# Sync-queue schedule of the late constant loads, paced against the G0 patch gathers

A Trainium2 kernel in raw Bass, reviewed for correctness before it was run.

## The reference

~~~python
import numpy as np
import jax
import jax.numpy as jnp
def _softmax(x, axis=-1):
    return jax.nn.softmax(x, axis=axis)
def _gelu(x):
    return jax.nn.gelu(x, approximate=True)
def _silu(x):
    return jax.nn.silu(x)
def _sigmoid(x):
    return jax.nn.sigmoid(x)
def _layernorm(x, axis=-1, eps=1e-05):
    m = jnp.mean(x, axis=axis, keepdims=True)
    v = jnp.var(x, axis=axis, keepdims=True)
    return (x - m) / jnp.sqrt(v + eps)
def _scatter_add(tgt, idx, src, axis=0):
    return tgt.at[idx].add(src)
def _segment_sum(src, seg, n):
    return jax.ops.segment_sum(src, seg, n)
kernel_name = 'mk_vit_tower_d1_tok_img768_r4_f00210'
def setup_inputs(seed: int=0):
    np.random.seed(seed)
    _w = jnp.asarray
    def _rec_inputs():
        import jax
        import jax.numpy as jnp
        _rk = jax.random.key(seed)
        x = -0.000596345 + 1.00056 * jax.random.normal(jax.random.fold_in(_rk, 1), (16, 3, 64, 64), jnp.float32)
        return x
    x = _rec_inputs()
    def _L0_tok_setup():
        import jax, jax.numpy as jnp
        import numpy as np
        B = 16
        IMG = 64
        CH = 3
        EMBED = 64
        GP = 16
        PRE = [1, 2, 4]
        N_LEVELS = 3
        FUSED = EMBED * N_LEVELS
        def hilbert_flat_indices(n):
            t = np.arange(n * n, dtype=np.int64)
            x = np.zeros(n * n, dtype=np.int64)
            y = np.zeros(n * n, dtype=np.int64)
            s = 1
            while s < n:
                rx = 1 & t // 2
                ry = 1 & (t ^ rx)
                swap = ry == 0
                flip = swap & (rx == 1)
                x = np.where(flip, s - 1 - x, x)
                y = np.where(flip, s - 1 - y, y)
                x2 = np.where(swap, y, x)
                y2 = np.where(swap, x, y)
                x, y = (x2, y2)
                x = x + s * rx
                y = y + s * ry
                t = t // 4
                s *= 2
            return y * n + x
        def _level(x, idx, W, b, p, gp):
            Bsz, C, H, _ = x.shape
            h = H // p
            t = x.reshape(Bsz, C, h, p, h, p).transpose(0, 2, 4, 3, 5, 1).reshape(Bsz, h * h, p * p * C)
            t = t[:, idx]
            t = t.reshape(Bsz, h * h // gp, gp * p * p * C)
            return t @ W.T + b
        def _interp_linear(x, n_out):
            L = x.shape[1]
            pos = (jnp.arange(n_out, dtype=jnp.float32) + 0.5) * (L / n_out) - 0.5
            pos = jnp.clip(pos, 0.0, L - 1)
            i0 = jnp.floor(pos).astype(jnp.int32)
            i1 = jnp.minimum(i0 + 1, L - 1)
            w = (pos - i0).astype(x.dtype)
            return x[:, i0] * (1.0 - w)[None, :, None] + x[:, i1] * w[None, :, None]
        key = jax.random.key(seed)
        ks = jax.random.split(key, 9)
        inp = {'x': jax.random.normal(ks[0], (B, CH, IMG, IMG), jnp.float32)}
        for i, p in enumerate(PRE):
            din = CH * p * p * GP
            inp[f'W{i}'] = jax.random.normal(ks[1 + 2 * i], (EMBED, din), jnp.float32) * din ** (-0.5)
            inp[f'b{i}'] = jax.random.normal(ks[2 + 2 * i], (EMBED,), jnp.float32) * 0.02
        inp['Wf'] = jax.random.normal(ks[7], (FUSED, FUSED), jnp.float32) * FUSED ** (-0.5)
        inp['bf'] = jax.random.normal(ks[8], (FUSED,), jnp.float32) * 0.02
        for i, p in enumerate(PRE):
            inp[f'idx{i}'] = jnp.asarray(hilbert_flat_indices(IMG // p), jnp.int32)
        return inp
    _L0_tok_all = _L0_tok_setup()
    _L0_tok_in = {k: v for k, v in _L0_tok_all.items() if k in ('W0', 'b0', 'W1', 'b1', 'W2', 'b2', 'Wf', 'bf', 'idx0', 'idx1', 'idx2')}
    del _L0_tok_all
    def _L0_attn_setup():
        import jax, jax.numpy as jnp
        import numpy as np
        B, S, D, H = (8, 256, 192, 12)
        HS = D // H
        key = jax.random.key(seed)
        k1, k2, k3 = jax.random.split(key, 3)
        x = jax.random.normal(k1, (B, S, D), dtype=jnp.float32)
        W_attn = jax.random.normal(k2, (D, 3 * H * HS), dtype=jnp.float32) * 0.02
        b_attn = jnp.zeros((3 * H * HS,), dtype=jnp.float32)
        W_proj = jax.random.normal(k3, (H * HS, D), dtype=jnp.float32) * 0.02
        b_proj = jnp.zeros((D,), dtype=jnp.float32)
        return {'x': x, 'W_attn': W_attn, 'b_attn': b_attn, 'W_proj': W_proj, 'b_proj': b_proj}
    _L0_attn_all = _L0_attn_setup()
    _L0_attn_in = {k: v for k, v in _L0_attn_all.items() if k in ('W_attn', 'b_attn', 'W_proj', 'b_proj')}
    del _L0_attn_all
    def _L0_ffn_setup():
        import jax, jax.numpy as jnp
        import numpy as np
        DEPTH = 11
        def _fff_forward(inputs, weights_in, weights_out, depth=DEPTH):
            B, S, _ = inputs.shape
            n_nodes = weights_in.shape[0]
            max_index = n_nodes - 1
            all_logits = jnp.einsum('bsd,nd->bsn', inputs, weights_in)
            def step(prev_idx, _):
                sel = jnp.clip(prev_idx, 0, max_index)
                logits = jnp.take_along_axis(all_logits, sel[..., None], axis=-1)[..., 0]
                new_idx = jnp.clip(2 * sel + 1 + (logits > 0).astype(sel.dtype), 0, max_index)
                return (new_idx, (logits, new_idx))
            idx0 = jnp.zeros((B, S), dtype=jnp.int32)
            _, (logits_seq, idx_seq) = jax.lax.scan(step, idx0, None, length=depth - 1)
            logits = jnp.concatenate([jnp.zeros((1, B, S), all_logits.dtype), logits_seq], axis=0)
            node_idx = jnp.concatenate([idx0[None], idx_seq], axis=0)
            act = jax.nn.gelu(logits, approximate=False)
            onehot = jax.nn.one_hot(node_idx, n_nodes, dtype=act.dtype)
            coeff = jnp.einsum('dbs,dbsn->bsn', act, onehot)
            return jnp.einsum('bsn,nd->bsd', coeff, weights_out)
        key = jax.random.key(seed)
        k1, k2, k3 = jax.random.split(key, 3)
        B, S, D = (4, 1024, 192)
        n_nodes = 2 * DEPTH - 1
        return {'inputs': jax.random.normal(k1, (B, S, D), dtype=jnp.float32), 'weights_in': jax.random.normal(k2, (n_nodes, D), dtype=jnp.float32), 'weights_out': jax.random.normal(k3, (n_nodes, D), dtype=jnp.float32)}
    _L0_ffn_all = _L0_ffn_setup()
    _L0_ffn_in = {k: v for k, v in _L0_ffn_all.items() if k in ('weights_in', 'weights_out')}
    del _L0_ffn_all
    return {'x': x, 'L0_tok_W0': _L0_tok_in['W0'], 'L0_tok_b0': _L0_tok_in['b0'], 'L0_tok_W1': _L0_tok_in['W1'], 'L0_tok_b1': _L0_tok_in['b1'], 'L0_tok_W2': _L0_tok_in['W2'], 'L0_tok_b2': _L0_tok_in['b2'], 'L0_tok_Wf': _L0_tok_in['Wf'], 'L0_tok_bf': _L0_tok_in['bf'], 'L0_tok_idx0': _L0_tok_in['idx0'], 'L0_tok_idx1': _L0_tok_in['idx1'], 'L0_tok_idx2': _L0_tok_in['idx2'], 'L0_attn_W_attn': _L0_attn_in['W_attn'], 'L0_attn_b_attn': _L0_attn_in['b_attn'], 'L0_attn_W_proj': _L0_attn_in['W_proj'], 'L0_attn_b_proj': _L0_attn_in['b_proj'], 'L0_ffn_weights_in': _L0_ffn_in['weights_in'], 'L0_ffn_weights_out': _L0_ffn_in['weights_out']}
def reference(x, L0_tok_W0, L0_tok_b0, L0_tok_W1, L0_tok_b1, L0_tok_W2, L0_tok_b2, L0_tok_Wf, L0_tok_bf, L0_tok_idx0, L0_tok_idx1, L0_tok_idx2, L0_attn_W_attn, L0_attn_b_attn, L0_attn_W_proj, L0_attn_b_proj, L0_ffn_weights_in, L0_ffn_weights_out):
    import jax
    import jax.numpy as jnp
    def _L0_tok_ref(x, W0, b0, W1, b1, W2, b2, Wf, bf, idx0, idx1, idx2):
        import jax, jax.numpy as jnp
        import numpy as np
        B = 16
        IMG = 64
        CH = 3
        EMBED = 64
        GP = 16
        PRE = [1, 2, 4]
        N_LEVELS = 3
        FUSED = EMBED * N_LEVELS
        def hilbert_flat_indices(n):
            t = np.arange(n * n, dtype=np.int64)
            x = np.zeros(n * n, dtype=np.int64)
            y = np.zeros(n * n, dtype=np.int64)
            s = 1
            while s < n:
                rx = 1 & t // 2
                ry = 1 & (t ^ rx)
                swap = ry == 0
                flip = swap & (rx == 1)
                x = np.where(flip, s - 1 - x, x)
                y = np.where(flip, s - 1 - y, y)
                x2 = np.where(swap, y, x)
                y2 = np.where(swap, x, y)
                x, y = (x2, y2)
                x = x + s * rx
                y = y + s * ry
                t = t // 4
                s *= 2
            return y * n + x
        def _level(x, idx, W, b, p, gp):
            Bsz, C, H, _ = x.shape
            h = H // p
            t = x.reshape(Bsz, C, h, p, h, p).transpose(0, 2, 4, 3, 5, 1).reshape(Bsz, h * h, p * p * C)
            t = t[:, idx]
            t = t.reshape(Bsz, h * h // gp, gp * p * p * C)
            return t @ W.T + b
        def _interp_linear(x, n_out):
            L = x.shape[1]
            pos = (jnp.arange(n_out, dtype=jnp.float32) + 0.5) * (L / n_out) - 0.5
            pos = jnp.clip(pos, 0.0, L - 1)
            i0 = jnp.floor(pos).astype(jnp.int32)
            i1 = jnp.minimum(i0 + 1, L - 1)
            w = (pos - i0).astype(x.dtype)
            return x[:, i0] * (1.0 - w)[None, :, None] + x[:, i1] * w[None, :, None]
        Ws = [(idx0, W0, b0, PRE[0]), (idx1, W1, b1, PRE[1]), (idx2, W2, b2, PRE[2])]
        outs = [_level(x, idx, W, b, p, GP) for idx, W, b, p in Ws]
        n_tokens = outs[0].shape[1]
        outs = [outs[0]] + [_interp_linear(o, n_tokens) for o in outs[1:]]
        y = jnp.concatenate(outs, axis=-1)
        return y @ Wf.T + bf
    def _L0_attn_ref(x, W_attn, b_attn, W_proj, b_proj):
        import jax, jax.numpy as jnp
        import numpy as np
        B, S, D, H = (8, 256, 192, 12)
        HS = D // H
        b, s, d = x.shape
        qkv = (x @ W_attn + b_attn).reshape(b, s, 3, H, HS)
        q, k, v = (qkv[:, :, 0], qkv[:, :, 1], qkv[:, :, 2])
        scale = jnp.sqrt(jnp.asarray(HS, dtype=x.dtype))
        scores = jnp.einsum('bqhd,bkhd->bhqk', q, k) / scale
        causal = jnp.tril(jnp.ones((s, s), dtype=bool))
        scores = jnp.where(causal, scores, -jnp.inf)
        attn = jax.nn.softmax(scores, axis=-1)
        out = jnp.einsum('bhqk,bkhd->bqhd', attn, v).reshape(b, s, H * HS)
        return out @ W_proj + b_proj
    def _L0_ffn_ref(inputs, weights_in, weights_out):
        import jax, jax.numpy as jnp
        import numpy as np
        DEPTH = 11
        def _fff_forward(inputs, weights_in, weights_out, depth=DEPTH):
            B, S, _ = inputs.shape
            n_nodes = weights_in.shape[0]
            max_index = n_nodes - 1
            all_logits = jnp.einsum('bsd,nd->bsn', inputs, weights_in)
            def step(prev_idx, _):
                sel = jnp.clip(prev_idx, 0, max_index)
                logits = jnp.take_along_axis(all_logits, sel[..., None], axis=-1)[..., 0]
                new_idx = jnp.clip(2 * sel + 1 + (logits > 0).astype(sel.dtype), 0, max_index)
                return (new_idx, (logits, new_idx))
            idx0 = jnp.zeros((B, S), dtype=jnp.int32)
            _, (logits_seq, idx_seq) = jax.lax.scan(step, idx0, None, length=depth - 1)
            logits = jnp.concatenate([jnp.zeros((1, B, S), all_logits.dtype), logits_seq], axis=0)
            node_idx = jnp.concatenate([idx0[None], idx_seq], axis=0)
            act = jax.nn.gelu(logits, approximate=False)
            onehot = jax.nn.one_hot(node_idx, n_nodes, dtype=act.dtype)
            coeff = jnp.einsum('dbs,dbsn->bsn', act, onehot)
            return jnp.einsum('bsn,nd->bsd', coeff, weights_out)
        return _fff_forward(inputs, weights_in, weights_out)
    h = _L0_tok_ref(x, L0_tok_W0, L0_tok_b0, L0_tok_W1, L0_tok_b1, L0_tok_W2, L0_tok_b2, L0_tok_Wf, L0_tok_bf, L0_tok_idx0, L0_tok_idx1, L0_tok_idx2)
    h = h + _L0_attn_ref(_layernorm(h, axis=-1), L0_attn_W_attn, L0_attn_b_attn, L0_attn_W_proj, L0_attn_b_proj)
    h = h + _L0_ffn_ref(_layernorm(h, axis=-1), L0_ffn_weights_in, L0_ffn_weights_out)
    return h
_drawn_inputs = setup_inputs
def setup_inputs(seed=0):
    import zlib
    import numpy as np
    out = dict(_drawn_inputs(seed))
    spreads = {'L0_attn_b_attn': (0.0, 0.1), 'L0_attn_b_proj': (0.0, 0.1)}
    factors = {}
    for name, (base, spread) in spreads.items():
        noise = np.random.default_rng([zlib.crc32(name.encode()), seed]).standard_normal(out[name].shape)
        drawn = base * np.exp(spread * noise) if base else spread * noise
        out[name] = jnp.asarray(drawn.astype(out[name].dtype))
    for name, factor in factors.items():
        out[name] = (out[name] * factor).astype(out[name].dtype)
    return out
~~~

## The kernel before

This version passed the check below.

Parts that the change does not touch are left out, as marked.

~~~python
import concourse.bass as bass
from concourse import mybir
from contextlib import ExitStack
B, CH, IMG = 16, 3, 64
GP, EMB = 16, 64
D = 3 * EMB
S = IMG * IMG // GP
P = 128
TT = S // P
NT = B * TT
H, HS = 12, 16
HALF = D // 2
F0, F1, F2 = CH, 4 * CH, 16 * CH
T1, T2 = S // 4, S // 16
NODES = 21
NP = 32
QD = 4
BLOCKS = 2 * D // P
CHUNKS = (IMG // 2) ** 2 // P
OHRING = 3
NQ = NT // QD
XQ = 4
NH = NT // 2
KO = 6 * NODES
EPS = 1e-5
PARTS = 3
KQ = 6 * HS
KM = KQ + 2
G = 3
HG = H // G
SU = 9
VRING, RING = 4, 3
REST = D - P
SQ = 32
SCALE = 0.25
LOWEST = -3.0e38
ROUNDS = (slice(2, 3), slice(0, 2))
TERMS = (((0, 1, 2), (3, 4), (5,)), ((0, 3, 5), (1, 4), (2,)))
def after(engine, semaphore, count):
    if count > 0:
        engine.wait_ge(semaphore, count)
class Image:
    def __init__(self, pair, off):
        self.pair, self.off = pair, off
        number = off if isinstance(pair, int) else None
        self.first, self.second, self.late, self.last = number == 0, number == 1, number == B - 2, number == B - 1
    def __add__(self, n):
        return Image(self.pair, self.off + n)
    def __sub__(self, n):
        return Image(self.pair, self.off - n)
    def count(self, per, more=0):
        return self.pair * (2 * per) + (self.off * per + more)
def vit_tower_kernel(nc, x0, x1, x2, ix0, ix2, w0, w1t, w2t, wft, bcol, bf,
                     wa, bqk, bvc, wp, bp, wint, wext, sel, identf, identb, maskq, maskv, interp, onesk, ix1r, iota,
                     out):
    fp32, bf16, i32 = mybir.dt.float32, mybir.dt.bfloat16, mybir.dt.int32
    ALU = mybir.AluOpType
    ACT = mybir.ActivationFunctionType
    AX = mybir.AxisListType
    ctx = ExitStack()
    with ctx:
        def sb(name, shape, dt=fp32):
            return ctx.enter_context(nc.sbuf_tensor(name, shape, dt))
        def sem(name):
            return ctx.enter_context(nc.semaphore(name))
        ID = sb("ID", [P, P])
        CARRY = sb("CARRY", [1, 2])
        WARM = sb("WARM", [1, 2])
        IDB = sb("IDB", [P, P], bf16)
        MASKQ = sb("MASKQ", [P, 4, P], bf16)
        MASKV = sb("MASKV", [P, S], bf16)
        W0S = sb("W0S", [EMB, GP * F0])
        W1S = sb("W1S", [HALF, 2, EMB])
        W2S = sb("W2S", [2 * F2, GP // 2, EMB])
        WFS = sb("WFS", [P, 3, D])
        WQ = sb("WQ", [P, 2, 2 * P])
        WV = sb("WV", [P, 2, P + D])
        WP = sb("WP", [P, 3, D])
        WIN = sb("WIN", [HALF, 2, NP])
        SEL = sb("SEL", [KO, PARTS])
        W6 = sb("W6", [KO, D], bf16)
        BC = sb("BC", [P, 3])
        BFB = sb("BFB", [P, D])
        BQK = sb("BQK", [P, BLOCKS])
        BVC = sb("BVC", [P, 2])
        BP = sb("BP", [P, D])
        BPV = sb("BPV", [P, D])
        I0 = sb("I0", [P, TT * GP], i32)
        I2 = sb("I2", [P, 2], i32)
        C0 = sb("C0", [GP * F0, D])
        HT = sb("HT", [P, NT, D])
        ST = sb("ST", [P, NT, 6])
        MV = sb("MV", [P, NT, 2])
        VE = sb("VE", [P, NT])
        SD = sb("SD", [P, NT])
        RSTD = sb("RSTD", [P, NT])
        NMR = sb("NMR", [P, NT])
        XN = sb("XN", [P, TT, D])
        XNT = sb("XNT", [P, 2, S])
        PART = [sb(f"PART{i}", [P, BLOCKS, S], bf16) for i in range(2 * PARTS)]
        RES = sb("RES", [P, BLOCKS, S])
        QS = [sb(f"QS{i}", [KM, H, S], bf16) for i in range(RING)]
        KS = [sb(f"KS{i}", [KM, H, S], bf16) for i in range(RING)]
        VA = [sb(f"VA{i}", [P, TT, H, 32]) for i in range(VRING)]
        MX = sb("MX", [P, TT, H])
        MP = sb("MP", [P, G, TT, 2, HG], bf16)
        MT = sb("MT", [2 * HG, G, S], bf16)
        OB = sb("OB", [P, G, S // SQ, SQ])
        RC = sb("RC", [P, G, S // SQ])
        ON = sb("ON", [P, (S + P) // SQ, SQ])
        ONT = sb("ONT", [P, S + P])
        H2 = sb("H2", [P, TT, D])
        ST2 = sb("ST2", [P, TT, 6])
        with ExitStack() as early:
            tok = lambda name, shape, dt=fp32: early.enter_context(nc.sbuf_tensor(name, shape, dt))
            G0 = tok("G0", [P, TT, GP * F0, B])
            G1 = tok("G1", [P, GP // 2 * F1, B])
            G2 = tok("G2", [P, 2 * F2, B])
            G1T = tok("G1T", [HALF, 2, B, T1])
            G2T = tok("G2T", [2 * F2, GP // 2, B, T2])
            X1 = tok("X1", [P, CHUNKS, F1 * B])
            IR = tok("IR", [P, GP * T1], i32)
            IOTA = tok("IOTA", [P, CHUNKS])
            OH = [tok(f"OH{i}", [P, GP * T1]) for i in range(OHRING)]
            E1 = tok("E1", [P, B * T1])
            E2 = tok("E2", [P, B * T2])
            Z2 = tok("Z2", [P, 2, D])
            LHB = tok("LHB", [P, TT, P])
            LH = tok("LH", [P, NT, P])
            RH = tok("RH", [P, B, D])
        WEX, WR = H2[0:KO, 0, :], H2[0:KO, 1, :]
        WPART = ON[0:KO, :, :].rearrange("p t d -> p (t d)").bitcast(bf16)[:, 0:PARTS * D].rearrange("p (n d) -> p n d", n=PARTS)
        PT = sb("PT", [P, SU, 512])
        X2 = sb("X2", [P, XQ * QD, D])
        X2T = [sb(f"X2T{i}", [HALF, 2, QD * P]) for i in range(2)]
        JUNK = X2[:, :, :].rearrange("p t d -> p (t d)")
        LGT = sb("LGT", [P, P])
        LG = sb("LG", [P, NT, NP])
        GE = sb("GE", [P, NT, NODES])
        SG = sb("SG", [P, NT, NODES])
        NS = sb("NS", [P, NT, NODES])
        RE = sb("RE", [P, NT, 22])
        QQ = sb("QQ", [P, NT, 10])
        QE = sb("QE", [P, NT, 12])
        CO = sb("CO", [P, NT, NODES])
        CR = sb("CR", [P, NT, NODES])
        C6 = sb("C6", [P, NT, KO], bf16)
        COT = [sb(f"COT{i}", [KO, QD * P], bf16) for i in range(2)]
        BANK = [ctx.enter_context(nc.psum_tensor(f"bank{i}", [P, 512], fp32)) for i in range(8)]
        ld_first = sem("ld_first")
        ht_ps, ht_ok = sem("ht_ps"), sem("ht_ok")
        ld_idx, ld_const, ld_interp, ld_z2 = sem("ld_idx"), sem("ld_const"), sem("ld_interp"), sem("ld_z2")
        g2_in = sem("g2_in")
        pt_ps, lh_ok, lhb_ok, rhc_ok = sem("pt_ps"), sem("lh_ok"), sem("lhb_ok"), sem("rhc_ok")
        ld_w6, ld_late, carry_init = sem("ld_w6"), sem("ld_late"), sem("carry_init")
        ld_row, oh_ok, oh_ps = sem("ld_row"), sem("oh_ok"), sem("oh_ps")
        x1_in = [sem(f"x1_in{i}") for i in range(CHUNKS)]
        g1a_ok, g1d_ok = sem("g1a_ok"), sem("g1d_ok")
        g0_in = [sem(f"g0_in{t}") for t in range(TT)]
        pe_a, pe_d = sem("pe_a"), sem("pe_d")
        act_a, dve_d = sem("act_a"), sem("dve_d")
        va_init = sem("va_init")
        stat, var_ok, sd_ok, rstd_ok, nmr_ok = sem("stat"), sem("var_ok"), sem("sd_ok"), sem("rstd_ok"), sem("nmr_ok")
        xn_ok, xt_ps, xnt_ok, q_ps, p0_ok, r_ok, p1_ok, p2_ok = [
            sem(n) for n in ("xn_ok", "xt_ps", "xnt_ok", "q_ps", "p0_ok", "r_ok", "p1_ok", "p2_ok")]
        stacked = [[sem(f"stacked_{w}{i}") for i in range(2)] for w in "qk"]
        third_ps, v_ps, v_ok = sem("third_ps"), sem("v_ps"), sem("v_ok")
        s_ps, max_ok, mh_ok, mp_ok, mt_ps, mt_ok = [
            sem(n) for n in ("s_ps", "max_ok", "mh_ok", "mp_ok", "mt_ps", "mt_ok")]
        st_ps, exp_ok, av_ps, ot_ok, cut_ok, carried = [sem(n) for n in ("st_ps", "exp_ok", "av_ps", "ot_ok", "cut_ok", "carried")]
        m_in = [sem(f"m_in{g}") for g in range(G)]
        rc_ok, on_ok, ont_ok, pj_ps, h2_ok = [
            sem(n) for n in ("rc_ok", "on_ok", "ont_ok", "pj_ps", "h2_ok")]
        w6_ok, x2p_ok, lgt_ok, lt_ps, ch_ok, cr_ok, cm_ok, c6_ok = [
            sem(n) for n in ("w6_ok", "x2p_ok", "lgt_ok", "lt_ps", "ch_ok", "cr_ok", "cm_ok", "c6_ok")]
        st2_ok, mv2_ok = sem("st2_ok"), sem("mv2_ok")
        ld_ones = sem("ld_ones")
        bpv_ps, bpv_ok, hb_ok = sem("bpv_ps"), sem("bpv_ok"), sem("hb_ok")
        x2_ok, x2t_ps, x2t_ok, lg_ps, lg_ok, ge_ok, tree = [
            sem(n) for n in ("x2_ok", "x2t_ps", "x2t_ok", "lg_ps", "lg_ok", "ge_ok", "tree")]
        co_ok, cot_ps, cot_ok, o_ps, o_ok = [
            sem(n) for n in ("co_ok", "cot_ps", "cot_ok", "o_ps", "o_ok")]
        out_ok = sem("out_ok")
        N_FIRST, N_CONST, N_LATE = 9, 5, 7
        S_BANK = [0, 1]
        T_BANK = [2, 3]
        O_BANK = [4, 5]
        MA, MB = 6, 7
        M_BANK = [MA, MA, O_BANK[1]]
        W_BANK = [O_BANK[0], O_BANK[0], MB]
        OUT_BANK = [2, 3, 6, 7]
        L_BANK = [O_BANK[0], MB]
        PAIRS = B // 2
        ORDER = ((0, 0), (0, 1), (0, 2), (0, 3), (1, 0), (0, 4), (0, 5), (0, 6), (0, 7)) + tuple((1, q) for q in range(1, PAIRS))
        HEADS, SECOND, OTHERS = slice(0, 2 * TT), slice(2 * TT, 4 * TT), slice(4 * TT, NT)
        def parts(b):
            return PART[PARTS * (b.off % 2):PARTS * (b.off % 2 + 1)]
        def pair(k):
            return 2 * ((k + 1) % 2) if k else 0
        block = ctx.enter_context(nc.Block())
        @block.sync
        def _(sp):
            for t, src in ((I2, ix2), (I0, ix0)):
                sp.dma_start(t[:, :], src).then_inc(ld_idx, 16)
            sp.dma_start(IR[:, :], ix1r.rearrange("(a n) -> a n", a=1).broadcast_to([P, GP * T1])).then_inc(ld_row, 16)
            sp.dma_start(IOTA[:, :], iota).then_inc(ld_row, 16)
            for s in range(CHUNKS):
                sp.dma_start(X1[:, s, :], x1[s * P:(s + 1) * P, :]).then_inc(x1_in[s], 16)
            sp.dma_start(LHB[:, :, :].rearrange("k t n -> k (t n)"), interp).then_inc(ld_interp, 16)
            sp.wait_ge(g2_in, 32)
            sp.dma_start(WEX, wext).then_inc(ld_w6, 16)
            sp.dma_start(SEL[:, :], sel).then_inc(ld_w6, 16)
            sp.dma_start(BQK[:, :], bqk).then_inc(ld_const, 16)
            sp.dma_start(WQ[:, 0, :], wa[0:P, 0:2 * P]).then_inc(ld_const, 16)
            sp.dma_start(WQ[REST:P, 1, :], wa[P:D, 0:2 * P]).then_inc(ld_const, 16)
            sp.dma_start(WV[:, 0, :], wa[REST:D, 2 * P:]).then_inc(ld_const, 16)
            sp.dma_start(WV[0:REST, 1, :], wa[0:REST, 2 * P:]).then_inc(ld_const, 16)
            sp.wait_ge(act_a, 6)
            for b in range(B):
                r = (b % 8) * T2
                sp.dma_start(RH[GP * F0:GP * F0 + T2, b, :], Z2[r:r + T2, b // 8, :]).then_inc(ld_z2, 16)
            sp.dma_start(BVC[:, :], bvc).then_inc(ld_late, 16)
            sp.dma_start(BP[:, :], bp.rearrange("(a n) -> a n", a=1).broadcast_to([P, D])).then_inc(ld_late, 16)
            sp.dma_start(WP[:, :, :], wp.rearrange("(k p) n -> p k n", k=3)).then_inc(ld_late, 16)
            sp.dma_start(IDB[:, :], identb).then_inc(ld_late, 16)
            sp.dma_start(MASKQ[:, :, :], maskq.rearrange("q (a k) -> q a k", a=1).broadcast_to([P, 4, P])).then_inc(ld_late, 16)
            sp.dma_start(WIN[:, :, :], wint.rearrange("(k p) n -> p k n", k=2)).then_inc(ld_late, 16)
            sp.dma_start(MASKV[:, :], maskv).then_inc(ld_late, 16)
            for i in range(RING):
                sp.dma_start(KS[i][KQ:KM, :, :].rearrange("r h s -> r (h s)"), onesk).then_inc(ld_ones, 16)
            def stack(f, w, n):
                sp.wait_ge((p0_ok, p1_ok, p2_ok)[n], f.count(2, 2))
                dst = (QS, KS)[w][f.off % RING]
                for k in TERMS[w][n]:
                    sp.dma_start(dst[HS * k:HS * (k + 1), :, :].rearrange("r h s -> r (h s)"),
                                 parts(f)[n][EMB * w:EMB * (w + 1), :, :].rearrange("p m s -> p (m s)")).then_inc(stacked[w][f.off % 2], 16)
            def maxima(b, g):
                sp.wait_ge(mt_ok, b.count(G, g + 1))
                sp.dma_start(QS[b.off % RING][KQ:KM, HG * g:HG * (g + 1), :], MT[:, g, :]).then_inc(m_in[g], 16)
            first = Image(0, 0)
            stack(first, 0, 0)
            for part in range(1, PARTS):
                for w in range(2):
                    stack(first, w, part)
            for n in range(B):
                b, f = Image(0, n), Image(0, n + 1)
                if n + 1 < B:
                    if n > 1:
                        sp.wait_ge(st_ps, SU * (n - 1))
                    stack(f, 0, 0)
                    stack(f, 1, 1)
                    stack(f, 0, 1)
                maxima(b, 0)
                if n + 1 < B:
                    stack(f, 1, 0)
                    stack(f, 1, 2)
                maxima(b, 1)
                if n + 1 < B:
                    stack(f, 0, 2)
                maxima(b, 2)
            for k in range(NQ):
                sp.wait_ge(o_ok, 2 * k + 2)
                sp.dma_start(out[QD * k * P:QD * (k + 1) * P, :].rearrange("(t p) d -> p t d", p=P),
                             HT[:, QD * k:QD * (k + 1), :]).then_inc(out_ok, 16)
            sp.wait_ge(out_ok, 16 * NQ)
        @block.gpsimd
        def _(pool):
            pool.memset(CARRY[:, :], 0.0).then_inc(carry_init, 1)
            pool.memset(WARM[:, :], 1.0).then_inc(carry_init, 1)
            pool.wait_ge(carry_init, 2)
            pool.wait_ge(ld_idx, 32)
            for j in range(2):
                pool.indirect_dma_start(G2[:, F2 * j:F2 * (j + 1), :].rearrange("p f b -> p (f b)"), None, x2, bass.IndirectOffsetOnAxis(ap=I2[:, j:j + 1], axis=0)).then_inc(g2_in, 16)
            for t in range(TT):
                for g in range(GP):
                    j = t * GP + g
                    pool.indirect_dma_start(G0[:, t, F0 * g:F0 * (g + 1), :].rearrange("p f b -> p (f b)"), None, x0, bass.IndirectOffsetOnAxis(ap=I0[:, j:j + 1], axis=0)).then_inc(g0_in[t], 16)
            def low(b, w):
                pool.wait_ge(p1_ok, b.count(2, w + 1))
                pool.tensor_tensor(parts(b)[2][:, ROUNDS[w], :], RES[:, ROUNDS[w], :], parts(b)[1][:, ROUNDS[w], :], ALU.subtract).then_inc(p2_ok, 1)
            def biased(b):
                pool.wait_ge(xn_ok, b.count(1, 1))
                if b.first:
                    pool.wait_ge(bpv_ok, 1)
                hv = HT[:, TT * b.off:TT * (b.off + 1), :]
                pool.tensor_tensor(hv, hv, BPV[:, :].rearrange("p (a d) -> p a d", a=1).broadcast_to([P, TT, D]), ALU.add).then_inc(hb_ok, 1)
            def causal(b, g, own):
                n = 2 * g + own
                if not (b.first and n == 0):
                    pool.wait_ge(carried, b.count(6, n))
                pool.wait_ge(exp_ok, b.count(SU, 3 * g + 2 + own))
                pool.tensor_tensor(CARRY[:, 1:2], CARRY[:, 0:1], CARRY[:, 0:1], ALU.add).then_inc(carried, 1)
                for r in ([0, 1], [2])[own]:
                    n = 2 if r < 2 else 4
                    e = PT[:, 3 * g + r, :].rearrange("p (h q) -> p h q", h=n)[:, :, 0:P]
                    pool.affine_select(out=e, in_=e, compare_op=ALU.is_ge, fill=0.0, base=0,
                                       pattern=[[0, n], [1, P]], channel_multiplier=-1).then_inc(cut_ok, 1)
            def normalise(b):
                pool.wait_ge(rc_ok, b.count(1, 1))
                if not b.first:
                    pool.wait_ge(ont_ok, (b - 1).count(1, 1))
                wide = ON[:, 0:S // SQ, :].rearrange("p b (g d) -> p g b d", g=2)
                pool.tensor_tensor(wide, OB[:, 0:2, :, 0:HS], RC[:, 0:2, :].rearrange("p g (b a) -> p g b a", a=1).broadcast_to([P, 2, S // SQ, HS]),
                                   ALU.mult).then_inc(on_ok, 1)
                rest = ON[:, S // SQ:, :].rearrange("p b (t d) -> p t b d", t=TT)
                pool.tensor_tensor(rest, OB[:, 2, :, 0:HS].rearrange("p (t b) d -> p t b d", t=TT),
                                   RC[:, 2, :].rearrange("p (t b a) -> p t b a", t=TT, a=1).broadcast_to([P, TT, P // SQ, HS]), ALU.mult).then_inc(on_ok, 1)
            def step(b):
                f = b + 2
                biased(b)
                if not b.first:
                    causal(b - 1, 2, 0)
                    causal(b - 1, 2, 1)
                if f.off < B:
                    low(f, 0)
                causal(b, 0, 0)
                causal(b, 0, 1)
                if f.off < B:
                    low(f, 1)
                causal(b, 1, 0)
                causal(b, 1, 1)
                if not b.first:
                    normalise(b - 1)
            low(Image(0, 0), 0)
            low(Image(0, 1), 0)
            low(Image(0, 1), 1)
            for n in range(B):
                step(Image(0, n))
            causal(Image(0, B - 1), 2, 0)
            causal(Image(0, B - 1), 2, 1)
            for k in range(2, NQ):
                if k == 4:
                    normalise(Image(0, B - 1))
                pool.wait_ge(nmr_ok, 4 if k < NQ - 1 else 5)
                if k >= XQ:
                    pool.wait_ge(x2t_ps, k - XQ + 1)
                for j in range(QD * k + 2, QD * k + 4):
                    ins = nc.gpsimd.tensor_scalar(X2[:, j % (XQ * QD), :], HT[:, j, :], RSTD[:, j:j + 1], NMR[:, j:j + 1], ALU.mult, ALU.add)
                ins.then_inc(x2p_ok, 1)
            pool.wait_ge(ch_ok, 1)
            nc.gpsimd.tensor_tensor(CR[:, 0:NH, :], CO[:, 0:NH, :], C6[:, 0:NH, 0:NODES], ALU.subtract).then_inc(cr_ok, 1)
            pool.wait_ge(cm_ok, 1)
            nc.gpsimd.tensor_tensor(C6[:, 0:NH, 5 * NODES:], CR[:, 0:NH, :], C6[:, 0:NH, 3 * NODES:4 * NODES], ALU.subtract).then_inc(c6_ok, 1)
        @block.scalar
        def _(act):
            act.dma_start(ID[:, :], identf).then_inc(ld_first, 16)
            for h in range(2):
                act.dma_start(W2S[h * F2:(h + 1) * F2, :, :],
                             w2t[h * GP // 2 * F2:(h + 1) * GP // 2 * F2, :].rearrange("(g f) e -> f g e", g=GP // 2)).then_inc(ld_first, 16)
            for h in range(2):
                act.dma_start(WFS[h * EMB:(h + 1) * EMB, :, :], wft.rearrange("(l e) o -> e l o", l=3)).then_inc(ld_first, 16)
            act.dma_start(W0S[:, :], w0).then_inc(ld_first, 16)
            act.dma_start(BC[:, :], bcol).then_inc(ld_first, 16)
            act.dma_start(BFB[:, :], bf.rearrange("(a n) -> a n", a=1).broadcast_to([P, D])).then_inc(ld_first, 16)
            act.dma_start(W1S[:, :, :], w1t.rearrange("(g f) e -> f g e", g=2)).then_inc(ld_first, 16)
            act.wait_ge(carry_init, 2)
            nc.scalar.activation(WARM[:, 0:1], WARM[:, 1:2], ACT.Sqrt)
            lh = LH[:, :, :].rearrange("k (b t) n -> k b t n", t=TT)
            def filters(t):
                nc.scalar.copy(lh[:, :, t, :], LHB[:, t, :].rearrange("k (a n) -> k a n", a=1).broadcast_to([P, B, P])).then_inc(lhb_ok, 1)
            act.wait_ge(ld_interp, 16)
            filters(0)
            filters(1)
            act.wait_ge(ld_first, 16 * N_FIRST)
            for q in range(4):
                act.wait_ge(pe_a, q + 1)
                nc.scalar.copy(G2T[:, :, :, :].rearrange("f g b t -> f b g t")[:, 4 * q:4 * q + 4, :, :],
                               BANK[q][0:2 * F2, :].rearrange("f (b g t) -> f b g t", b=4, t=T2)).then_inc(act_a, 1)
            act.wait_ge(pe_a, 5)
            nc.scalar.activation(E2[:, :], BANK[0][:, 0:B * T2], ACT.Identity, bias=BC[:, 2:3]).then_inc(act_a, 1)
            act.wait_ge(pe_a, 6)
            nc.scalar.copy(Z2[:, :, :], BANK[1][:, 0:2 * D].rearrange("p (a d) -> p a d", a=2)).then_inc(act_a, 1)
            act.wait_ge(dve_d, 2)
            nc.scalar.copy(RH[0:GP * F0, :, :], C0[:, :].rearrange("p (a d) -> p a d", a=1).broadcast_to([GP * F0, B, D])).then_inc(rhc_ok, 1)
            def patches_t(t, q):
                act.wait_ge(pt_ps, 4 * t + q + 1)
                nc.scalar.copy(lh[0:GP * F0, 4 * q:4 * q + 4, t, :],
                               BANK[q % 2][0:GP * F0, :].rearrange("k (b n) -> k b n", b=4)).then_inc(lh_ok, 1)
            patches_t(0, 0)
            patches_t(0, 1)
            for j in (1, 3):
                act.wait_ge(oh_ps, CHUNKS)
                nc.scalar.copy(G1[:, 2 * F1 * j:2 * F1 * (j + 1), :].rearrange("p f b -> p (f b)"), BANK[4 + j][:, 0:2 * F1 * B]).then_inc(g1a_ok, 1)
            for n, q in enumerate((1, 3)):
                act.wait_ge(pe_a, 7 + n)
                nc.scalar.copy(G1T[:, :, 4 * q:4 * q + 4, :],
                               BANK[(2, 3, 0, 1)[q]][0:HALF, :].rearrange("p (b g t) -> p g b t", b=4, g=2)).then_inc(act_a, 1)
            for c in range(2):
                act.wait_ge(pe_a, 9 + c)
                nc.scalar.activation(E1[:, c * 512:(c + 1) * 512], BANK[2 + c][:, :], ACT.Identity, bias=BC[:, 1:2]).then_inc(act_a, 1)
            def tokens(t, q):
                n = ORDER.index((t, q))
                act.wait_ge(ht_ps, n + 1)
                nc.scalar.copy(HT[:, :, :].rearrange("p (b t) d -> p b t d", t=TT)[:, 2 * q:2 * q + 2, t, :],
                               BANK[2 + n % 2][:, 0:2 * D].rearrange("p (b d) -> p b d", b=2)).then_inc(ht_ok, 1)
            def deviations(round_, tiles):
                act.wait_ge(var_ok, round_)
                nc.scalar.activation(SD[:, tiles], VE[:, tiles], ACT.Sqrt).then_inc(sd_ok, 1)
            def front(b):
                act.wait_ge(xt_ps, b.count(1, 1))
                nc.scalar.copy(XNT[:, :, :], BANK[O_BANK[1]][:, :].rearrange("p (k s) -> p k s", k=2)).then_inc(xnt_ok, 1)
            def norm(b):
                act.wait_ge(nmr_ok, 2 if b.off < 4 else 3)
                act.wait_ge(xt_ps, b.count(1))
                for t in range(TT):
                    k = TT * b.off + t
                    ins = nc.scalar.activation(XN[:, t, :], HT[:, k, :], ACT.Identity, bias=NMR[:, k:k + 1], scale=RSTD[:, k:k + 1])
                ins.then_inc(xn_ok, 1)
            def values(b):
                act.wait_ge(v_ps, b.count(1, 1))
                if b.first:
                    act.wait_ge(va_init, 2 * VRING)
                if b.off >= VRING:
                    act.wait_ge(av_ps, (b - VRING + 1).count(3))
                nc.scalar.copy(VA[b.off % VRING][:, :, :, 0:HS], BANK[MA][:, 0:2 * D].rearrange("p (t h d) -> p t h d", t=TT, h=H)).then_inc(v_ok, 1)
            def first_part(b, w):
                act.wait_ge((third_ps, q_ps)[w], b.count(1, 1))
                if b.off >= 2 and w == 0:
                    for i in range(2):
                        act.wait_ge(stacked[i][b.off % 2], 6 * 16 * (b.off // 2))
                bank, blocks = (BANK[MB], (0, 1)) if w else (BANK[O_BANK[1]], (2,))
                for n, m in enumerate(blocks):
                    ins = nc.scalar.activation(parts(b)[0][:, m, :], bank[:, n * S:(n + 1) * S], ACT.Identity, bias=BQK[:, m:m + 1])
                ins.then_inc(p0_ok, 1)
            def middle(b, w):
                act.wait_ge(r_ok, b.count(2, w + 1))
                nc.scalar.copy(parts(b)[1][:, ROUNDS[w], :], RES[:, ROUNDS[w], :]).then_inc(p1_ok, 1)
            def exp(b, par, v):
# ... lines 429 to 545 left out
            def coefficient_parts(u):
                rows = slice(u * NH, (u + 1) * NH)
                act.wait_ge(co_ok, u + 1)
                nc.scalar.copy(C6[:, rows, 0:3 * NODES].rearrange("p t (a n) -> p t a n", a=3),
                               CO[:, rows, :].rearrange("p t (a n) -> p t a n", a=1).broadcast_to([P, NH, 3, NODES])).then_inc(ch_ok, 1)
                act.wait_ge(cr_ok, u + 1)
                nc.scalar.copy(C6[:, rows, 3 * NODES:5 * NODES].rearrange("p t (a n) -> p t a n", a=2),
                               CR[:, rows, :].rearrange("p t (a n) -> p t a n", a=1).broadcast_to([P, NH, 2, NODES])).then_inc(cm_ok, 1)
            def coefficients_t(k):
                act.wait_ge(cot_ps, k + 1)
# ... lines 556 to 586 left out
        def _(dve):
# ... lines 588 to 619 left out
            def sums(q):
                dve.wait_ge(pe_d, 5 + q)
                nc.vector.tensor_tensor(RH[T1:P, 2 * q:2 * q + 2, :], BANK[4 + q % 4][T1:P, 0:2 * D].rearrange("p (b d) -> p b d", b=2),
                                        BFB[T1:P, :].rearrange("p (a d) -> p a d", a=1).broadcast_to([T1, 2, D]), ALU.add).then_inc(dve_d, 1)
            done = [0]
            def statistics(t, q):
# ... lines 626 to 651 left out
            def row_max(b, par, u):
# ... lines 653 to 657 left out
                if g == 0:
                    if b.first and r == 0:
                        dve.wait_ge(ld_late, 16 * N_LATE)
                    t, keys, heads = (0, P, HG) if r == 0 else (1, S, 2)
                    for j in range(heads):
                        h = j if r == 0 else 2 * (r - 1) + j
                        n = (2 * r + j) * S if r else j * P
                        ins = nc.vector.tensor_tensor_reduce(JUNK[:, n:n + keys], bank[:, j * keys:(j + 1) * keys], MASKV[:, S - keys:S], 1.0, LOWEST,
                                                             ALU.add, ALU.max, MX[:, t, h:h + 1])
                    ins.then_inc(max_ok, 1)
# ... lines 668 to 791 left out
            dve.wait_ge(bpv_ps, 1)
            nc.vector.tensor_tensor(BPV[:, :], BANK[O_BANK[0]][:, 0:D], BP[:, :], ALU.add).then_inc(bpv_ok, 1)
            statistics(0, 4)
            statistics(0, 5)
# ... lines 796 to 898 left out
        def _(pe):
# ... lines 900 to 914 left out
            def patches_t(t, q):
                if q == 0:
                    pe.wait_ge(g0_in[t], 16 * GP)
                if t == 0 and q < 2:
                    pe.wait_ge(act_a, 5 + q)
# ... lines 920 to 956 left out
            ins.then_inc(pe_a, 1)
            nc.tensor.matmul(BANK[2][:, 0:D], BC[0:EMB, 0:1].broadcast_to([EMB, P]), WFS[0:EMB, 0, :], start=True, stop=True).then_inc(pe_d, 1)
            nc.tensor.matmul(BANK[3][0:GP * F0, 0:D], W0S[:, :], WFS[0:EMB, 0, :], start=True, stop=True).then_inc(pe_d, 1)
            pick(5)
# ... lines 961 to 1039 left out
            def project(b):
# ... lines 1041 to 1045 left out
                for t in range(TT):
                    nc.tensor.matmul(BANK[MA][:, t * D:(t + 1) * D], ONT[:, t * P:(t + 1) * P], WP[:, 0, :], start=t == 0, stop=False, skip_group_check=True)
                for t in range(TT):
                    ins = nc.tensor.matmul(BANK[MA][:, t * D:(t + 1) * D], ONT[:, S:S + P], WP[:, 1 + t, :], start=False, stop=True, skip_group_check=True)
                ins.then_inc(pj_ps, 1)
            def scores(b, par, u):
# ... lines 1052 to 1059 left out
                if r == 0:
# ... lines 1061 to 1063 left out
                    if g == 0:
                        ins.then_inc(s_ps, 1)
                        return
                    nc.tensor.matmul(bank[:, :], IDB[:, :], MASKQ[:, :, :].rearrange("p a k -> p (a k)"), start=False, stop=True).then_inc(s_ps, 1)
                else:
                    for j in range(2):
                        h = HG * g + 2 * (r - 1) + j
                        ins = nc.tensor.matmul(bank[:, j * S:(j + 1) * S], QS[b.off % RING][0:KQ, h, P:S], KS[b.off % RING][0:KQ, h, :], start=j == 0, stop=g == 0 and j == 1)
                    if g == 0:
                        ins.then_inc(s_ps, 1)
                        return
                    nc.tensor.matmul(bank[:, :].rearrange("p (h k) -> p h k", h=2)[:, :, P:S], IDB[:, :], MASKQ[:, 0:2, :],
                                     start=False, stop=True).then_inc(s_ps, 1)
            def max_t(b, g):
# ... lines 1078 to 1094 left out
                for t in range(TT):
                    ins = nc.tensor.transpose(BANK[M_BANK[g]][0:2 * HG, t * P // 2:(t + 1) * P // 2].bitcast(bf16),
                                              MP[:, g, t, :, :].rearrange("p a h -> p (a h)"), IDB[:, :])
                ins.then_inc(mt_ps, 1)
            def scores_t(b, par, v):
# ... lines 1100 to 1237 left out
            xn_t(first)
            pe.wait_ge(ld_late, 16 * N_LATE)
            nc.tensor.matmul(BANK[O_BANK[0]][:, 0:D], BVC[:, 0:1].broadcast_to([P, P]), WP[:, 0, :], start=True, stop=False)
            nc.tensor.matmul(BANK[O_BANK[0]][:, 0:D], BVC[:, 1:2].broadcast_to([P, P]), WP[:, 1, :], start=False, stop=True).then_inc(bpv_ps, 1)
            pe.wait_ge(ld_const, 16 * N_CONST)
            heads(first)
# ... lines 1244 to 1272 left out
            def logits(k):
# ... lines 1274 to 1278 left out
                for c in range(2):
                    for j in range(QD):
                        ins = nc.tensor.matmul(BANK[O_BANK[1]][NP * j:NP * (j + 1), 0:P], WIN[:, c, :], X2T[k % 2][:, c, j * P:(j + 1) * P],
                                               start=c == 0, stop=c == 1, skip_group_check=True)
                ins.then_inc(lg_ps, 1)
# ... lines 1284 to 1313 left out
            def coefficients_t(k):
# ... lines 1315 to 1319 left out
                for j in range(QD):
                    ins = nc.tensor.transpose(BANK[k % 2][0:KO, j * P // 2:(j + 1) * P // 2].bitcast(bf16), C6[:, QD * k + j, :], IDB[:, :])
                ins.then_inc(cot_ps, 1)
            def output(k):
# ... lines 1324 to 1352 left out
def kernel(x, L0_tok_W0, L0_tok_b0, L0_tok_W1, L0_tok_b1, L0_tok_W2, L0_tok_b2, L0_tok_Wf, L0_tok_bf,
# ... lines 1354 to 1382 left out
    arrays = {
# ... lines 1384 to 1389 left out
        "wa": np.concatenate([by_width(w_attn[:, :2 * D]), w_attn[:, 2 * D:]], 1), "bqk": by_width(b_attn[:2 * D]).reshape(BLOCKS, P).T,
        "bvc": np.stack([by_lane(b_attn[2 * D:], 0), by_lane(b_attn[2 * D:], 1)], 1),
        "wp": np.concatenate([by_lane(np.asarray(L0_attn_W_proj), n) for n in range(3)]), "bp": np.asarray(L0_attn_b_proj),
        "wint": np.concatenate([win, np.zeros((NP - NODES, D), np.float32)]).T,
        "wext": np.concatenate([wout] * 6),
        "sel": np.repeat(np.eye(PARTS, dtype=np.float32)[[0, 1, 2, 0, 1, 0]], NODES, 0),
        "identf": np.eye(P, dtype=np.float32), "identb": np.eye(P, dtype=np.float32).astype(bf16),
        "maskq": np.where(tri, np.float32(0), masked).astype(bf16),
        "maskv": np.concatenate([np.zeros((P, P), np.float32), np.where(tri, np.float32(0), masked)], 1).astype(bf16),
        "interp": np.concatenate([np.zeros((GP * F0, S), np.float32), _interp(T2), _interp(T1)]),
        "onesk": np.ones((2, H * S), np.float32).astype(bf16),
# ... lines 1401 to 1405 left out
    args = [nc.dram_tensor(n, a.shape, mybir.dt.from_np(a.dtype), kind="ExternalInput").ap() for n, a in arrays.items()]
    out = nc.dram_tensor("out", (B * S, D), mybir.dt.float32, kind="ExternalOutput").ap()
# ... lines 1408 to 1411 left out
~~~

## The change

The seven constants needed from the attention stage onward (BVC, BP, WP, IDB, MASKQ, WIN, MASKV) used to load only after the Z2 row copies, late enough to delay the first image. This version issues them earlier, while the tokeniser is still gathering patches. To keep them from crowding the gathers on the shared DMA engines, each load is released by the progress of the first G0 tile: one after two gathers, one after four, and so on to twelve, which releases the last two.

~~~diff
--- before.py
+++ after.py
@@ -214,19 +214,25 @@
             sp.dma_start(WQ[:, 0, :], wa[0:P, 0:2 * P]).then_inc(ld_const, 16)
             sp.dma_start(WQ[REST:P, 1, :], wa[P:D, 0:2 * P]).then_inc(ld_const, 16)
             sp.dma_start(WV[:, 0, :], wa[REST:D, 2 * P:]).then_inc(ld_const, 16)
             sp.dma_start(WV[0:REST, 1, :], wa[0:REST, 2 * P:]).then_inc(ld_const, 16)
+            sp.wait_ge(g0_in[0], 2 * 16)
+            sp.dma_start(BVC[:, :], bvc).then_inc(ld_late, 16)
+            sp.wait_ge(g0_in[0], 4 * 16)
+            sp.dma_start(BP[:, :], bp.rearrange("(a n) -> a n", a=1).broadcast_to([P, D])).then_inc(ld_late, 16)
+            sp.wait_ge(g0_in[0], 6 * 16)
+            sp.dma_start(WP[:, :, :], wp.rearrange("(k p) n -> p k n", k=3)).then_inc(ld_late, 16)
+            sp.wait_ge(g0_in[0], 8 * 16)
+            sp.dma_start(IDB[:, :], identb).then_inc(ld_late, 16)
+            sp.wait_ge(g0_in[0], 10 * 16)
+            sp.dma_start(MASKQ[:, :, :], maskq.rearrange("q (a k) -> q a k", a=1).broadcast_to([P, 4, P])).then_inc(ld_late, 16)
+            sp.wait_ge(g0_in[0], 12 * 16)
+            sp.dma_start(WIN[:, :, :], wint.rearrange("(k p) n -> p k n", k=2)).then_inc(ld_late, 16)
+            sp.dma_start(MASKV[:, :], maskv).then_inc(ld_late, 16)
             sp.wait_ge(act_a, 6)
             for b in range(B):
                 r = (b % 8) * T2
                 sp.dma_start(RH[GP * F0:GP * F0 + T2, b, :], Z2[r:r + T2, b // 8, :]).then_inc(ld_z2, 16)
-            sp.dma_start(BVC[:, :], bvc).then_inc(ld_late, 16)
-            sp.dma_start(BP[:, :], bp.rearrange("(a n) -> a n", a=1).broadcast_to([P, D])).then_inc(ld_late, 16)
-            sp.dma_start(WP[:, :, :], wp.rearrange("(k p) n -> p k n", k=3)).then_inc(ld_late, 16)
-            sp.dma_start(IDB[:, :], identb).then_inc(ld_late, 16)
-            sp.dma_start(MASKQ[:, :, :], maskq.rearrange("q (a k) -> q a k", a=1).broadcast_to([P, 4, P])).then_inc(ld_late, 16)
-            sp.dma_start(WIN[:, :, :], wint.rearrange("(k p) n -> p k n", k=2)).then_inc(ld_late, 16)
-            sp.dma_start(MASKV[:, :], maskv).then_inc(ld_late, 16)
             for i in range(RING):
                 sp.dma_start(KS[i][KQ:KM, :, :].rearrange("r h s -> r (h s)"), onesk).then_inc(ld_ones, 16)
             def stack(f, w, n):
                 sp.wait_ge((p0_ok, p1_ok, p2_ok)[n], f.count(2, 2))
~~~

## The check

The check is the build for the chip, then a run in the instruction-level simulator with its race detector on. The run must end, and the outputs must be finite and agree with the reference within bounds. The ways it can end:

A. it passes
B. a data race: two accesses to the same memory (SBUF, PSUM or DRAM) that nothing orders, a PSUM bank conflict among them
C. a semaphore race: a wait that different increments can meet, or an increment or clear that is not ordered with a wait and can change what the wait sees
D. deadlock or hang: instructions wait on each other for ever, whether the build finds the cycle, the simulator stops, or the run times out
E. NaN or inf turns up in an output or on the way
F. wrong values: finite, but they differ from the reference by more than the check allows
G. a read of memory that was never written or still holds another tile's data, or an access out of bounds
H. the build refuses the kernel: no space, an operand or instruction that the hardware rules do not allow, or a check of the builder such as low-precision accumulation
I. the chip stops the program with an error

## The review, before the run

**Destinations.** BVC, BP, WP, IDB, MASKQ, WIN and MASKV are allocated with `sb(...)` before `with ExitStack() as early`. They therefore share no bytes with G0, G1, OH, RH or the later PT and X2. The aliases in view (WEX and WR in H2, WPART in ON, JUNK in X2) touch none of them. Loading earlier overwrites nothing that the shown code uses.

**Readers.** There are still seven increments of `ld_late`, and `N_LATE` is 7. The shown consumers wait for the whole sum: `pe.wait_ge(ld_late, 16 * N_LATE)` before the BVC matmuls, and `dve.wait_ge(ld_late, 16 * N_LATE)` before MASKV is read. BPV reads BP behind `bpv_ps`, which follows the PE wait. This is safe.

**Deadlock.** SP now blocks on `g0_in[0]` before `sp.wait_ge(act_a, 6)`. Pool issues the G0 gathers after `carry_init`, which it raises itself, and after `ld_idx` 32, whose loads are SP's first two DMAs. No gather waits for anything SP issues later. All loads for `ld_row`, `x1_in`, `ld_interp`, `ld_w6` and `ld_const` are queued before the new waits. `act_a` reaches 6 from G2 and the `ld_first` loads on the Activation queue. The largest new target is 192 of 256, so every wait ends.

**Z2 to RH copies.** They are still behind `act_a` 6. `KS` ones and `stack` keep their order. Shapes and access patterns of the moved DMAs are unchanged, and so are the numerics.

**The waits on `g0_in[0]`.** This place deserves the least trust. Pool issues sixteen indirect DMAs for t = 0, each with `.then_inc(g0_in[t], 16)`, back to back with no wait between them. All sixteen can be in flight on one semaphore, whose final value is 256. Until now the shown reader waited only for the full sum, `pe.wait_ge(g0_in[t], 16 * GP)`, which only all sixteen completions can meet.

The new `sp.wait_ge(g0_in[0], 2 * 16)` asks for 32 of 256. Gathers 0 and 1 can meet it, but so can 3 and 7. So can a mixture of partial completions, since each DMA raises the count by one per engine. The waits for 64, 96, 128, 160 and 192 have the same defect.

The Trainium skill's DMA page says that DMAs from one issuing queue do not complete in order, and that two DMAs in flight on one semaphore can fill each other's count. It asks for one semaphore per in-flight slot. Program order on Pool therefore does not settle which increments satisfy 32.

The rest of the kernel, where shown, obeys that rule or waits for the full count. `x1_in` has one semaphore per chunk although all chunks go down one queue. `stacked` is split by parity, and its intermediate waits come when the next use of that parity cannot yet have started. `g2_in`, `ld_idx`, `ld_first` and `ld_const` are awaited in full where shown.

One defence is that the waits only pace the loads. No byte of G0 is read behind them, so data stays right whichever gathers land first. That rules out wrong values and a data race, but it does not make the wait determinate. A detector that checks semaphores looks at increments against waits, not at what the waiter reads afterwards. It would accept this only if it treated gathers from one Pool queue as completing in order.

**Remaining doubt.** Elided code might use one of the moved buffers as early scratch, but nothing shown suggests it.

A 21%, B 3%, C 72%, D 1%, E 0.5%, F 1%, G 0.5%, H 0.5%, I 0.5%

Forecast: C

## The result

The version failed with a semaphore race.

~~~text
SemaphoreRace: SP (I-74) waits for semaphore $128 g0_in0 >= 32, which can be met by Pool (I-530) (incremented it to 16), Pool (I-533) (incremented it to 32) and also by Pool (I-572) (incremented it to 240), Pool (I-575) (incremented it to 256): on hardware the wait may pass after either.
~~~

## The repair

A later version passed the same check. Against the failing version:

~~~diff
--- before.py
+++ after.py
@@ -209,29 +209,28 @@
             sp.dma_start(LHB[:, :, :].rearrange("k t n -> k (t n)"), interp).then_inc(ld_interp, 16)
             sp.wait_ge(g2_in, 32)
             sp.dma_start(WEX, wext).then_inc(ld_w6, 16)
             sp.dma_start(SEL[:, :], sel).then_inc(ld_w6, 16)
             sp.dma_start(BQK[:, :], bqk).then_inc(ld_const, 16)
             sp.dma_start(WQ[:, 0, :], wa[0:P, 0:2 * P]).then_inc(ld_const, 16)
             sp.dma_start(WQ[REST:P, 1, :], wa[P:D, 0:2 * P]).then_inc(ld_const, 16)
             sp.dma_start(WV[:, 0, :], wa[REST:D, 2 * P:]).then_inc(ld_const, 16)
             sp.dma_start(WV[0:REST, 1, :], wa[0:REST, 2 * P:]).then_inc(ld_const, 16)
-            sp.wait_ge(g0_in[0], 2 * 16)
+            sp.wait_ge(oh_ps, 1)
             sp.dma_start(BVC[:, :], bvc).then_inc(ld_late, 16)
-            sp.wait_ge(g0_in[0], 4 * 16)
+            sp.wait_ge(oh_ps, 2)
             sp.dma_start(BP[:, :], bp.rearrange("(a n) -> a n", a=1).broadcast_to([P, D])).then_inc(ld_late, 16)
-            sp.wait_ge(g0_in[0], 6 * 16)
+            sp.wait_ge(oh_ps, 3)
             sp.dma_start(WP[:, :, :], wp.rearrange("(k p) n -> p k n", k=3)).then_inc(ld_late, 16)
-            sp.wait_ge(g0_in[0], 8 * 16)
+            sp.wait_ge(oh_ps, 4)
             sp.dma_start(IDB[:, :], identb).then_inc(ld_late, 16)
-            sp.wait_ge(g0_in[0], 10 * 16)
+            sp.wait_ge(oh_ps, 5)
             sp.dma_start(MASKQ[:, :, :], maskq.rearrange("q (a k) -> q a k", a=1).broadcast_to([P, 4, P])).then_inc(ld_late, 16)
-            sp.wait_ge(g0_in[0], 12 * 16)
             sp.dma_start(WIN[:, :, :], wint.rearrange("(k p) n -> p k n", k=2)).then_inc(ld_late, 16)
             sp.dma_start(MASKV[:, :], maskv).then_inc(ld_late, 16)
             sp.wait_ge(act_a, 6)
             for b in range(B):
                 r = (b % 8) * T2
                 sp.dma_start(RH[GP * F0:GP * F0 + T2, b, :], Z2[r:r + T2, b // 8, :]).then_inc(ld_z2, 16)
             for i in range(RING):
                 sp.dma_start(KS[i][KQ:KM, :, :].rearrange("r h s -> r (h s)"), onesk).then_inc(ld_ones, 16)
             def stack(f, w, n):
~~~

## Why

The fault is the set of new waits on part of `g0_in[0]`, the first being `sp.wait_ge(g0_in[0], 2 * 16)`.

For `t = 0`, Pool's loop over `g in range(GP)` issues sixteen gathers. Each is an `indirect_dma_start` ending in `.then_inc(g0_in[t], 16)`, and no wait stands between them. All sixteen can be in flight together on one semaphore, whose final value is 16 × 16 = 256.

The tool's numbers fit this. In issue order the gathers raise the count to 16, 32, …, 240, 256. The message gives I-530 for 16, I-533 for 32, I-572 for 240 and I-575 for 256. By value these are gathers 0, 1, 14 and 15, and the instruction numbers, three apart per gather, agree.

SP waits for 32, which any two of the sixteen increments can supply. Issue order on Pool does not fix which two finish first. The tool therefore names both the first pair and the last pair as able to meet the wait.

The old kernel passed with the same gathers. Its shown reader, `pe.wait_ge(g0_in[t], 16 * GP)`, needs 256, which only all sixteen together can reach. The gathers did not change; only a partial wait on their shared count was added.

The waits for 64, 96, 128, 160 and 192 have the same shape, since each is below 256. The tool named only the first, so no run shows a report on the others.

The repair deletes all six waits on `g0_in[0]`. Five become `sp.wait_ge(oh_ps, 1)` to `sp.wait_ge(oh_ps, 5)`. The wait for `12 * 16` goes without a replacement, so WIN and MASKV follow MASKQ directly.

This cures the fault rather than hiding it, because the pacing now hangs on a different count. The increments of `oh_ps` are among the lines left out. Its name and `act.wait_ge(oh_ps, CHUNKS)`, with CHUNKS = (64 / 2)² / 128 = 8, suggest one increment from TensorE per chunk. The Trainium skill's TensorE page says matmuls complete in program order, so a count of 3 would then always mean the first three chunks.

The passing run supports this reading: the checker accepted those intermediate waits. It also shows that SP does not deadlock on `oh_ps`. The loads named `ld_row` and `x1_in` are queued on SP ahead of the new waits.

Moving the seven `ld_late` loads ahead of `sp.wait_ge(act_a, 6)` is not the fault. The repair keeps that order, the destinations and the seven increments.

Deleting the partial waits with no replacement would also remove the reported race, at the price of the pacing (not run). The evidence does not say whether pacing by `oh_ps` spreads the loads as well as pacing by gathers would have.

## On a chip

On a chip the wait could pass after a different set of gathers than the first two, or on a mixture of partial completions, because the Trainium skill's DMA page says that transfers finish independently and fill a shared count. By the code shown the harm would be to timing: the waits release constant loads, nothing shown behind them relies on which G0 bytes have landed, and the shown reader of G0 waits for all 256. No hardware run is shown.

## The review in hindsight

The review was right, and for the right reason. The deciding step was to set the new target against the number of DMAs in flight on the semaphore: "asks for 32 of 256. Gathers 0 and 1 can meet it, but so can 3 and 7." The tool's message has that form, with gathers 14 and 15 as the other pair.

Two further steps held up. It contrasted the partial wait with `pe.wait_ge(g0_in[t], 16 * GP)`, which only the full set can meet; that explains why the earlier version passed with the same gathers. It also took up the argument that the waits "only pace the loads", let it rule out wrong values and a data race, and did not let it excuse the semaphore.

Its one way out for the change was a checker that takes gathers from one Pool queue as completing in order. The message closes that: it names the last two gathers as able to meet a wait for 32.

## What to carry to other kernels

When a change adds a wait on a semaphore that several DMAs raise, count how many can be in flight at that point. If no wait stands between those DMAs and the target is below the total that every DMA issued by then can raise, different subsets can meet it, even when one queue issues them all. Check that the target needs every increment that can arrive before the wait passes, or that the count is raised in a fixed order.

A wait used purely for pacing is judged by the same rule as one that guards data. Pace on a count raised in a fixed order, or give each in-flight transfer its own semaphore.
